# A change to a kernel

A Trainium2 kernel in raw Bass. Each change is traced through the code before it is run; then its result is given, and at the end why.

## The inputs

From the reference program:

~~~python
kernel_name = 'mk_seq_postln_d1_jaxref_r8_30e129'
~~~

The reference program's inputs, by name, type and shape:

~~~text
L0_attn_x: float32 [16, 512, 128]
L0_attn_w_qkv: float32 [128, 384]
L0_attn_b_qkv: float32 [384]
L0_attn_w_proj: float32 [128, 128]
L0_attn_b_proj: float32 [128]
L0_ffn_attn_nw: float32 [128]
L0_ffn_attn_nb: float32 [128]
L0_ffn_wg: float32 [128, 8]
L0_ffn_inter_w: float32 [8, 128, 512]
L0_ffn_inter_b: float32 [8, 512]
L0_ffn_output_w: float32 [8, 512, 128]
L0_ffn_output_b: float32 [8, 128]
L0_ffn_res_inter_w: float32 [128, 512]
L0_ffn_res_inter_b: float32 [512]
L0_ffn_res_output_w: float32 [512, 128]
L0_ffn_res_output_b: float32 [128]
L0_ffn_res_coef: float32 [128, 2]
~~~

## The kernel

This version passes the check below. Parts that the changes do not touch are left out, as marked.

~~~python
from contextlib import ExitStack
import concourse.bass as bass
from concourse import mybir
F32 = mybir.dt.float32
F32R = mybir.dt.float32r
BF16 = mybir.dt.bfloat16
U32 = mybir.dt.uint32
ALU = mybir.AluOpType
ACT = mybir.ActivationFunctionType
AX = mybir.AxisListType
P = 128
LN_EPS = 1e-5
GATE_LN_EPS = 1e-12
def build(nc, x_tok, x_T, w_attn, b_proj, small, inter_w, output_w, res_w, res_out_w, consts, out):
    NB, T, D = x_tok.shape
    J = T // P
    E, _, I = inter_w.shape
    IC = I // P
    S = NB * T
    CAP = max(4, -(-S // E))
    TPE = CAP // T
    NG = E + 2
    assert D == P and J == 4 and TPE == 2 and NB % 2 == 0
    slots_dram = nc.dram_tensor("slots_dram", [S, D], F32).ap()
    moe_dram = nc.dram_tensor("moe_dram", [S + 1, D], F32).ap()
    MS = 4
# ... lines 27 to 34 left out
    with ExitStack() as ctx:
        def sb(name, shape, dt=F32):
            return ctx.enter_context(nc.sbuf_tensor(name, shape, dt))
        def sem(name):
            return ctx.enter_context(nc.semaphore(name))
# ... lines 40 to 71 left out
        psum = [ctx.enter_context(nc.psum_tensor(f"bank{i}", [P, 512], F32)) for i in range(8)]
# ... lines 73 to 88 left out
        NT = E * TPE
# ... lines 90 to 104 left out
        back2_done = sem("back2_done")
        def wait(eng, s, n):
            if not isinstance(n, int) or n > 0:
                eng.wait_ge(s, n)
        EARLY = 2
        assert NB > 4 + EARLY
        def res_high(act, b, u):
            wait(act, in2_done, IC * (b - 1))
            act.activation(xH[:, u:u + 1], kept[:, bass.ds(b, 1), 1], ACT.Copy).then_inc(xH_ready, 1)
        def res_low(ve, b, u):
            ve.wait_ge(xH_ready, b + 1)
            wait(ve, in2_done, IC * (b - 1))
            ve.tensor_tensor(xL[:, u:u + 1], kept[:, bass.ds(b, 1), 1], xH[:, u:u + 1].bitcast(F32),
                             ALU.subtract).then_inc(xL_ready, 1)
        def res_up(pe, b, u, c):
            if c == 0:
                pe.wait_ge(xL_ready, b + 1)
            wait(pe, h2_ready, IC * (b - 1) + c + 1)
            q = slice(c * P, (c + 1) * P)
            pe.matmul(psum[c][:], resH[:, q], xH[:, u], start=True, stop=False)
            pe.matmul(psum[c][:], resL[:, q], xH[:, u], start=False, stop=False)
            pe.matmul(psum[c][:], resH[:, q], xL[:, u], start=False, stop=True).then_inc(in2_done, 1)
        def res_gelu(act, b, u, c):
            act.wait_ge(in2_done, IC * b + c + 1)
            wait(act, out2_done, b - 1)
            act.activation(h2[:, u, c], psum[c][:], ACT.Gelu_apprx_tanh, bias=res_bias[:, c:c + 1])\
                .then_inc(h2_ready, 1)
        def res_down(pe, b, u, c):
            if c == 0:
                wait(pe, rT_ready, b - 1)
            pe.wait_ge(h2_ready, IC * b + c + 1)
            mm = pe.matmul(psum[4 + 3 * u][:], res_out[:, c], h2[:, u, c], start=(c == 0), stop=(c == IC - 1))
            if c == IC - 1:
                mm.then_inc(out2_done, 1)
        def res_outT(act, b, u):
            act.wait_ge(out2_done, b + 1)
            wait(act, back2_done, b - 1)
            act.activation(rT[:, u], psum[4 + 3 * u][:], ACT.Identity, bias=res_obcol).then_inc(rT_ready, 1)
# ... lines 143 to 147 left out
        def load_tile(sp, t, u):
            wait(sp, sT_done, t - 1)
            sp.dma_start(s_in[:, u].rearrange("p j d -> p (j d)"), slots_t[:, bass.ds(t, 1)])\
                .then_inc(s_loaded[u], 16)
# ... lines 152 to 159 left out
        with ExitStack() as c1:
            def sb1(name, shape, dt=F32):
                return c1.enter_context(nc.sbuf_tensor(name, shape, dt))
            def sem1(name):
                return c1.enter_context(nc.semaphore(name))
# ... lines 165 to 235 left out
            xnT_ready = sem1("xnT_ready")
            xn_kept = [sem(f"xn_kept{i}") for i in range(2)]
            logit_done = sem1("logit_done")
            gate_step = sem1("gate_step")
# ... lines 240 to 243 left out
            GS = 12
            SS = 5
            W_DMAS = 3
            LAST = 3
            def real(b):
                return not isinstance(b, int) or 0 <= b < NB
            def schedule(eng, step):
                for i in range(5):
                    step(i, i % 2)
                with eng.Fori(0, (NB - 8) // 2) as n:
                    step(n * 2 + 5, 1)
                    step(n * 2 + 6, 0)
                for i in range(NB - 3, NB + LAST):
                    step(i, i % 2)
            with nc.Block() as block:
                @block.sync
                def _(sp):
                    def load_xt(b, u):
                        wait(sp, xtL_ready, b - 1)
                        sp.dma_start(xt_in[:, u], x_T[:, bass.ds(b * T, T)]).then_inc(xt_loaded[u], 16)
                    def load_x(b, u):
                        wait(sp, xb_ready, b - 1)
                        wait(sp, pv_done, b - 1)
                        sp.dma_start(x_in[:, u].rearrange("p j d -> p (j d)"),
                                     x_tok.rearrange("b (p j) d -> p b (j d)", j=J)[:, bass.ds(b, 1)])\
                            .then_inc(x_loaded[u], 16)
                    sp.dma_start(w_raw[:].rearrange("p n d -> p (n d)"), w_attn).then_inc(w_loaded, 16)
                    load_xt(0, 0)
                    load_xt(1, 1)
                    load_x(0, 0)
                    sp.dma_start(res_raw[:], res_w).then_inc(res_w_loaded, 16)
                    load_xt(2, 0)
                    slots_z = slots_dram.rearrange("(q p m r) d -> q p m (r d)", q=4, p=P, r=I // D)
                    def step(i, u):
                        v = 1 - u
                        if real(i + 3):
                            load_xt(i + 3, v)
                        if real(i + 1):
                            load_x(i + 1, v)
                        if real(i - 2):
                            sp.wait_ge(xnT_ready, i - 1)
                            sp.dma_start(kept[:, bass.ds(i - 2, 1)], xn_both[:, u]).then_inc(xn_kept[u], 16)
                        if isinstance(i, int) and i < 2:
                            sp.wait_ge(zero_set, 1)
                            for q in (2 * i, 2 * i + 1):
                                sp.dma_start(slots_z[q], zero_t[:].rearrange("p (a n) -> p a n", a=1)
                                             .broadcast_to([P, S // (4 * P * (I // D)), I])).then_inc(zeroed, 16)
                            if i == 1:
                                sp.dma_start(moe_dram[S:S + 1, :], zero_t[0:1, 0:D]).then_inc(zeroed, 16)
                    schedule(sp, step)
                    load_weights(sp, 0, 0)
                    load_weights(sp, 1, 1)
                    for k in range(2):
                        sp.wait_ge(xn_kept[k], 16 * NB // 2)
                    for k in range(2):
                        sp.wait_ge(scattered[k], 16 * J * NB // 2)
                    load_tile(sp, 0, 0)
                    load_tile(sp, 1, 1)
                @block.tensor
                def _(pe):
# ... lines 304 to 329 left out
                    def rank(b, u):
                        pe.wait_ge(mask_ready, b + 1)
                        pe.wait_ge(gate_step, GS * b + 1)
                        R = psum[7][:, 0:J * E].rearrange("p (j e) -> p j e", j=J)
# ... lines 334 to 379 left out
                    def step(i, u):
                        v = 1 - u
                        if real(i):
                            scores(i, u)
                        if real(i - 1):
                            values(i - 1, v, range(J - 1))
                        if real(i - 3):
                            rank(i - 3, v)
                        if real(i - 1):
                            values(i - 1, v, (J - 1,))
                        if isinstance(i, int) and i == NB + 1:
                            pe.wait_ge(res_loaded, 16)
                            pe.wait_ge(probT_ready, J * NB)
                            for c in range(IC):
                                res_down(pe, 0, 0, c)
                        if real(i + 1):
                            project(i + 1, v)
                        if real(i - 2):
                            turn_xn(i - 2, u)
                        if isinstance(i, int) and i == NB + 1:
                            res_up(pe, 1, 1, 0)
                        if real(i - 1):
                            out_proj(i - 1, v)
                        if real(i):
                            turn_probs(i, u, (0, 1))
                        if real(i - 2):
                            logits(i - 2, u)
                        if real(i):
                            turn_probs(i, u, (2, 3))
                        if isinstance(i, int) and i == NB:
                            pe.wait_ge(prob_ready, J * NB)
                            for c in range(IC):
                                res_up(pe, 0, 0, c)
                        if isinstance(i, int) and i == NB + 1:
                            for c in range(1, IC - 1):
                                res_up(pe, 1, 1, c)
                    schedule(pe, step)
                    res_up(pe, 1, 1, IC - 1)
                    pe.wait_ge(slot_step, SS * (NB - 1) + 1)
                    for c in range(IC):
                        res_down(pe, 1, 1, c)
                @block.scalar
                def _(act):
                    act.dma_start(vecs[:], small).then_inc(w_loaded, 16)
                    act.dma_start(bproj_row[:], b_proj.rearrange("(a d) -> a d", a=1)).then_inc(w_loaded, 16)
                    act.dma_start(cst[:], consts).then_inc(consts_loaded, 16)
                    act.dma_start(res_out[:], res_out_w.rearrange("(c p) d -> p c d", p=P)).then_inc(res_loaded, 16)
                    def x_high(b, u):
                        act.wait_ge(xt_loaded[u], (b // 2 + 1) * 16)
                        wait(act, scores_done, J * (b - 1))
                        act.activation(xtH[:, u], xt_in[:, u], ACT.Copy).then_inc(xtH_ready, 1)
                    def z_high(b, u):
                        act.wait_ge(z_done, b + 1)
                        wait(act, scores_done, J * (b - 1))
                        act.activation(zH[:, u], psum[0][:], ACT.Identity, bias=c_z[:]).then_inc(zH_ready, 1)
                    def exps(b, u):
                        for j in range(J):
                            act.wait_ge(max_ready, J * b + j + 1)
                            wait(act, t_done, J * (b - 1) + j + 1)
                            if j == 0:
                                wait(act, rinv_ready, b - 1)
                            act.activation(prob[:, j], psum[j][:], ACT.Exp, bias=nmax[:, u, j:j + 1],
                                           accum_out=rsum[:, u, j:j + 1]).then_inc(prob_ready, 1)
                    def normalise(b, u):
                        act.wait_ge(nb_ready, b + 1)
                        wait(act, xnT_done, b - 1)
                        wait(act, xn_kept[u], (b // 2) * 16)
                        wait(act, scattered[u], (b // 2) * 16 * J)
                        for j in range(J):
                            act.activation(xn[:, u, j], r1[:, u, j], ACT.Identity, bias=nb[:, u, j:j + 1],
                                           scale=rs[:, u, 0, j:j + 1]).then_inc(xn_ready, 1)
                    def gate_exp(b, u):
                        act.wait_ge(gate_step, GS * b + 4)
                        wait(act, gate_step, GS * (b - 1))
                        act.activation(gex[:, u], lgd[:], ACT.Exp).then_inc(gex_ready, 1)
                    def o_copy(b, u):
                        act.wait_ge(pv_done, b + 1)
                        wait(act, proj_done, b)
                        act.activation(oT[:], psum[6][:], ACT.Copy).then_inc(oT_ready, 1)
# ... lines 459 to 462 left out
                    def probT_copy(b, u, j):
                        act.wait_ge(t_done, J * b + j + 1)
                        wait(act, pv_done, b - 1)
                        act.activation(probT[:, u, :, j * P:(j + 1) * P],
                                       psum[4 + j % 2][:].rearrange("p (k q) -> p k q", k=J), ACT.Copy)\
                            .then_inc(probT_ready, 1)
                    x_high(0, 0)
                    act.wait_ge(prep, 6)
                    z_high(0, 0)
                    x_high(1, 1)
                    def step(i, u):
                        v = 1 - u
                        if real(i):
                            exps(i, u)
                        if isinstance(i, int) and i == NB + 1:
                            normalise(i - 2, u)
                        if real(i - 3):
                            gate_exp(i - 3, v)
                        if real(i - 2) and not (isinstance(i, int) and i == NB + 1):
                            normalise(i - 2, u)
                        if real(i + 2):
                            x_high(i + 2, u)
                        if real(i - 1):
                            o_copy(i - 1, v)
                        if real(i + 1):
                            z_high(i + 1, v)
                        if real(i - 2):
                            xnT_copy(i - 2, u)
                        if real(i):
                            for j in range(J):
                                probT_copy(i, u, j)
                        if isinstance(i, int) and NB - 1 <= i < NB - 1 + EARLY:
                            act.wait_ge(xn_kept[i - (NB - 1)], 16)
                            res_high(act, i - (NB - 1), i - (NB - 1))
                        if isinstance(i, int) and i == NB:
                            for c in range(IC):
                                res_gelu(act, 0, 0, c)
                        if isinstance(i, int) and i == NB + 1:
                            res_outT(act, 0, 0)
                    schedule(act, step)
                    for c in range(IC):
                        res_gelu(act, 1, 1, c)
                    res_outT(act, 1, 1)
                @block.vector
                def _(ve):
                    ve.memset(ones_b[:], 1.0).then_inc(prep, 1)
                    ve.memset(ones_row[:], 1.0).then_inc(prep, 1)
                    ve.wait_ge(prep_mm, 1)
                    scale = float(D) ** -0.5
                    ve.tensor_scalar(a_f[:], psum[0][:, 0:D], scale, None, ALU.mult).then_inc(prep, 1)
                    ve.wait_ge(prep, 3)
                    ve.tensor_copy(aH[:], a_f[:]).then_inc(prep, 1)
                    ve.wait_ge(prep, 4)
                    ve.tensor_tensor(aL[:], a_f[:], aH[:].bitcast(F32), ALU.subtract).then_inc(prep, 1)
                    ve.wait_ge(prep_mm, 4)
                    ve.tensor_scalar(c_z[:], psum[1][:, 0:1], scale, None, ALU.mult).then_inc(prep, 1)
                    ve.tensor_copy(w_vp[:], psum[2][:, 0:D]).then_inc(prep, 1)
                    ve.tensor_copy(b_vp[:], psum[3][:, 0:D]).then_inc(prep, 1)
                    ve.wait_ge(consts_loaded, 16)
                    ve.tensor_copy(ident_b[:], ident).then_inc(prep, 1)
                    ve.tensor_copy(upper_b[:], cst[:, P:2 * P]).then_inc(prep, 1)
                    ve.memset(tsum[:, 0], 0.0).then_inc(prep_w, 1)
                    ve.wait_ge(prep_w, 1)
                    ve.wait_ge(prep, 6)
                    def z_low(b, u):
                        ve.wait_ge(zH_ready, b + 1)
                        wait(ve, scores_done, J * (b - 1))
                        ve.scalar_tensor_tensor(zL[:, u], psum[0][:], c_z[:], zH[:, u].bitcast(F32),
                                                ALU.add, ALU.subtract).then_inc(zL_ready, 1)
                    def row_max(b, u, j):
                        ve.wait_ge(scores_done, J * b + j + 1)
# ... lines 534 to 541 left out
                    def slots_and_coefs(b, u):
                        s0, g0 = SS * b, GS * b
                        R = psum[7][:, 0:J * E].rearrange("p (j e) -> p j e", j=J)
# ... lines 545 to 569 left out
                    def slot_coef(b, u):
                        ve.wait_ge(gate_step, GS * (b + 1))
                        ve.scalar_tensor_tensor(coefs(b, 2), loc[:], float(CAP), cg[:, u], ALU.is_lt, ALU.mult)\
                            .then_inc(slot_step, 1)
# ... lines 574 to 577 left out
                    def x_norm(b, u):
                        ve.wait_ge(rinv_ready, b + 1)
                        ve.wait_ge(proj_done, b + 1)
                        ve.wait_ge(xb_ready, b + 1)
                        wait(ve, xn_ready, J * (b - 1))
                        for j in range(J):
                            ve.scalar_tensor_tensor(r1[:, u, j], psum[6][:, j * D:(j + 1) * D], rinv[:, j:j + 1],
                                                    xb[:, u, j], ALU.mult, ALU.add).then_inc(r1_ready, 1)
                        wait(ve, mom_step, MS * b)
                        for j in range(J):
                            ve.wait_ge(r1_ready, J * b + j + 1)
                            ve.bn_stats(stats[:, j], r1[:, u, j]).then_inc(stats_ready, 1)
                        ve.wait_ge(stats_ready, J * (b + 1))
                        wait(ve, nb_ready, b)
                        moments(ve, stats, mom, var, mom_step, MS * b)
                        ve.wait_ge(mom_step, MS * b + MS)
                        wait(ve, s_ready, b - 1)
                        ve.tensor_scalar(vq[:, u, 0:2],
                                         var[:].rearrange("p (a j) -> p a j", a=1).broadcast_to([P, 2, J]),
                                         1.0 + GATE_LN_EPS, GATE_LN_EPS * LN_EPS, ALU.mult, ALU.add)\
                            .then_inc(vq_ready, 1)
                        ve.tensor_scalar(vq[:, u, 2], var[:], LN_EPS, None, ALU.add).then_inc(vq_ready, 1)
                    def coefs(b, n):
                        return coef_all[:, bass.ds(b, 1), :, n]
                    def spread(t, n):
                        return t.rearrange("p (j a) -> p j a", a=1).broadcast_to([P, J, n])
                    def gate(b, u):
                        g0 = GS * b
                        def after(n):
                            ve.wait_ge(gate_step, g0 + n)
                        L = psum[7][:, 0:J * NG].rearrange("p (j e) -> p j e", j=J)
# ... lines 609 to 631 left out
                        ve.tensor_tensor(tsum[:, 1 - u], tsum[:, u], maskb[:, u], ALU.add).then_inc(gate_step, 1)
                    z_low(0, 0)
                    ve.wait_ge(res_w_loaded, 16)
                    ve.tensor_copy(resH[:], res_raw[:]).then_inc(prep_w, 1)
                    ve.wait_ge(prep_w, 2)
                    ve.tensor_tensor(resL[:], res_raw[:], resH[:].bitcast(F32), ALU.subtract).then_inc(prep_w, 1)
                    def step(i, u):
                        v = 1 - u
                        if real(i):
                            row_max(i, u, 0)
                            row_max(i, u, 1)
                        if real(i - 2):
                            norm_bias(i - 2, u)
                        if real(i):
                            row_max(i, u, 2)
                            row_max(i, u, 3)
                        if real(i - 3):
                            gate(i - 3, v)
                            slots_and_coefs(i - 3, v)
                        if real(i - 1):
                            row_sums(i - 1, v)
                        if real(i + 1):
                            z_low(i + 1, v)
                        if real(i - 3):
                            slot_coef(i - 3, v)
                        if real(i - 1):
                            x_norm(i - 1, v)
                        if isinstance(i, int) and NB - 1 <= i < NB - 1 + EARLY:
                            ve.wait_ge(xn_kept[i - (NB - 1)], 16)
                            res_low(ve, i - (NB - 1), i - (NB - 1))
                    schedule(ve, step)
                    ve.wait_ge(slot_step, SS * NB)
                    ve.wait_ge(gate_step, GS * NB)
                @block.gpsimd
                def _(po):
                    po.memset(zero_t[:], 0.0).then_inc(zero_set, 1)
                    po.memset(expo[:, 0:J], -0.5).then_inc(prep_g, 1)
                    po.memset(expo[:, J:2 * J], 0.5).then_inc(prep_g, 1)
                    po.memset(expo[:, 2 * J:3 * J], -0.5).then_inc(prep_g, 1)
                    po.memset(coef_mul[:], 1.0).then_inc(prep_g, 1)
                    po.wait_ge(prep_g, 4)
                    po.memset(coef_mul[:, :, 3], 2.0).then_inc(prep_g, 1)
                    po.wait_ge(w_loaded, 16 * W_DMAS)
                    po.tensor_copy(bv_b[:], b_v.broadcast_to([P, P])).then_inc(prep_g, 1)
                    po.wait_ge(prep_g, 6)
                    def x_low(b, u):
                        po.wait_ge(xtH_ready, b + 1)
                        wait(po, scores_done, J * (b - 1))
                        po.tensor_tensor(xtL[:, u], xt_in[:, u], xtH[:, u].bitcast(F32), ALU.subtract)\
                            .then_inc(xtL_ready, 1)
                    def x_bias(b, u):
                        po.wait_ge(x_loaded[u], (b // 2 + 1) * 16)
                        wait(po, r1_ready, J * (b - 1))
                        po.tensor_tensor(xb[:, u], x_in[:, u],
                                         b_vp[:].rearrange("p (a d) -> p a d", a=1).broadcast_to([P, J, D]),
                                         ALU.add).then_inc(xb_ready, 1)
                    def factors(b, u):
                        po.wait_ge(vq_ready, 2 * b + 2)
                        wait(po, xn_ready, J * (b - 1))
                        po.tensor_tensor(rs[:, u, 0], vq[:, u, 0], expo[:, 0:J], ALU.pow).then_inc(rs_ready, 1)
                        wait(po, s_ready, b - 1)
                        po.tensor_tensor(rs[:, u, 1:3], vq[:, u, 1:3],
                                         expo[:, J:3 * J].rearrange("p (a j) -> p a j", a=2), ALU.pow)\
                            .then_inc(rs_ready, 1)
                        po.wait_ge(rs_ready, 2 * b + 2)
                        po.tensor_tensor(coef_all[:, bass.ds(b, 1), :, 3], rs[:, u, 1], rs[:, u, 2], ALU.mult)\
                            .then_inc(s_ready, 1)
                    x_low(0, 0)
                    x_low(1, 1)
                    po.wait_ge(prep, 8)
                    def step(i, u):
                        v = 1 - u
                        if real(i - 2):
                            factors(i - 2, u)
                        if real(i):
                            x_bias(i, u)
                        if real(i + 2):
                            x_low(i + 2, u)
                        if real(i - 3):
                            if isinstance(i, int) and i == 3:
                                po.wait_ge(zeroed, 80)
                            scatter(po, i - 3, v)
                    schedule(po, step)
                    po.wait_ge(s_ready, NB)
                    po.wait_ge(slot_kept, NB)
        with ExitStack() as c2:
            def sb2(name, shape, dt=F32):
                return c2.enter_context(nc.sbuf_tensor(name, shape, dt))
            def sem2(name):
                return c2.enter_context(nc.semaphore(name))
# ... lines 722 to 750 left out
            def real(t):
                return not isinstance(t, int) or 0 <= t < NT
            def more(e):
                return not isinstance(e, int) or e < E
            def schedule(eng, step):
                for t in range(4):
                    step(t, t // 2, t)
                with eng.Fori(0, (NT - 8) // 4) as n:
                    for k in range(4):
                        step(n * 4 + (4 + k), n * 2 + (2 + k // 2), k)
                for t in range(NT - 4, NT + 2):
                    step(t, t // 2, t % 4)
            with nc.Block() as block:
                @block.sync
                def _(sp):
                    def store(t, u):
                        sp.wait_ge(e_ready, t + 1)
                        sp.dma_start(moe_t[:, bass.ds(t, 1)], e_out[:, u].rearrange("p j d -> p (j d)"))\
                            .then_inc(e_stored[u], 16)
                    def step(t, e, k):
                        if real(t + 2):
                            load_tile(sp, t + 2, k % 2)
                        if k % 2 == 1 and more(e + 2):
                            load_weights(sp, e + 2, k // 2)
                        if real(t - 2):
                            store(t - 2, k % 2)
                    schedule(sp, step)
                @block.tensor
                def _(pe):
                    def turn(t, k):
                        pe.wait_ge(s_loaded[k % 2], (t // 2 + 1) * 16)
                        wait(pe, sT_ready, t)
                        for j in range(J):
                            mm = pe.transpose(psum[6][:, j * P:(j + 1) * P], s_in[:, k % 2, j], ident)
                        mm.then_inc(sT_done, 1)
                    def up(t, e, k, c):
                        w = k // 2
                        if c == 0:
                            pe.wait_ge(sL_ready, t + 1)
                            pe.wait_ge(wiL_ready, e + 1)
                        wait(pe, h_ready, IC * (t - 1) + c + 1)
                        q = slice(c * P, (c + 1) * P)
                        pe.matmul(psum[c][:], wiH[:, w, q], sH[:, k % 2], start=True, stop=False)
                        pe.matmul(psum[c][:], wiL[:, w, q], sH[:, k % 2], start=False, stop=False)
                        pe.matmul(psum[c][:], wiH[:, w, q], sL[:, k % 2], start=False, stop=True).then_inc(in_done, 1)
                    def down(t, e, k, c):
                        w = k // 2
                        if c == 0:
                            pe.wait_ge(woL_ready, e + 1)
                            wait(pe, eT_ready, t)
                        pe.wait_ge(hL_ready, IC * t + c + 1)
                        pe.matmul(psum[4][:], woH[:, w, c], hH[:, k % 2, c], start=(c == 0), stop=False)
                        pe.matmul(psum[4][:], woL[:, w, c], hH[:, k % 2, c], start=False, stop=False)
                        pe.matmul(psum[4][:], woH[:, w, c], hL[:, k % 2, c], start=False, stop=(c == IC - 1))\
                            .then_inc(down_done, 1)
                    def back(t):
                        pe.wait_ge(eT_ready, t + 1)
                        wait(pe, e_ready, t)
                        for j in range(J):
                            mm = pe.transpose(psum[5][:, j * P:(j + 1) * P], eT[:, j * P:(j + 1) * P], ident)
                        mm.then_inc(back_done, 1)
                    turn(0, 0)
                    def step(t, e, k):
                        if real(t + 1):
                            turn(t + 1, (k + 1) % 4)
                        for c in range(IC):
                            if real(t):
                                up(t, e, k, c)
                            if isinstance(t, int) and t == NT:
                                pe.wait_ge(h_ready, IC * (NT - 1) + c + 1)
                                res_up(pe, EARLY, EARLY % 2, c)
                            if real(t - 1):
                                down(t - 1, e if k % 2 else e - 1, (k - 1) % 4, c)
                            if c == 1 and real(t - 2):
                                back(t - 2)
                    schedule(pe, step)
                @block.scalar
                def _(act):
                    def s_norm(t, u):
                        act.wait_ge(sT_done, t + 1)
                        wait(act, sL_ready, t)
                        act.activation(s_f[:], psum[6][:], ACT.Identity, bias=ln_b, scale=ln_w).then_inc(sT_ready, 1)
                    def gelu(t, e, k, c):
                        act.wait_ge(in_done, IC * t + c + 1)
                        if c == 0:
                            act.wait_ge(hb_ready, e + 1)
                        wait(act, hL_ready, IC * (t - 1) + c + 1)
                        act.activation(h[:, c], psum[c][:], ACT.Gelu_apprx_tanh,
                                       bias=hb[:, k // 2, c:c + 1]).then_inc(h_ready, 1)
                    def e_bias(t, w):
                        act.wait_ge(down_done, IC * (t + 1))
                        wait(act, back_done, t)
                        act.activation(eT[:], psum[4][:], ACT.Identity, bias=ob[:, w:w + 1]).then_inc(eT_ready, 1)
                    def e_copy(t, u):
                        act.wait_ge(back_done, t + 1)
                        wait(act, e_stored[u], (t // 2) * 16)
                        act.activation(e_out[:, u].rearrange("p j d -> p (j d)"), psum[5][:], ACT.Copy)\
                            .then_inc(e_ready, 1)
                    s_norm(0, 0)
                    def step(t, e, k):
                        if real(t + 1):
                            s_norm(t + 1, 1 - k % 2)
                        if isinstance(t, int) and t == NT - 1:
                            res_high(act, EARLY, EARLY % 2)
                        if real(t):
                            gelu(t, e, k, 0)
                            gelu(t, e, k, 1)
                        if isinstance(t, int) and t == NT:
                            for c in range(2):
                                res_gelu(act, EARLY, EARLY % 2, c)
                        if real(t - 2):
                            e_copy(t - 2, k % 2)
                        if real(t):
                            gelu(t, e, k, 2)
                            gelu(t, e, k, 3)
                        if isinstance(t, int) and t == NT:
                            res_high(act, EARLY + 1, (EARLY + 1) % 2)
                            for c in range(2, IC):
                                res_gelu(act, EARLY, EARLY % 2, c)
                        if real(t - 1):
                            e_bias(t - 1, (k - 1) % 4 // 2)
                    schedule(act, step)
                @block.gpsimd
                def _(po):
                    def split_out(e, w):
                        po.wait_ge(wo_loaded[w], (e // 2 + 1) * 16)
                        wait(po, down_done, IC * TPE * (e - 1))
                        po.tensor_tensor(woH[:, w], wo_in[:, w], zero_t[:, 0:I].rearrange("p (c d) -> p c d", c=IC), ALU.add).then_inc(woH_ready, 1)
                        po.wait_ge(woH_ready, e + 1)
                        po.tensor_tensor(woL[:, w], wo_in[:, w], woH[:, w].bitcast(F32), ALU.subtract)\
                            .then_inc(woL_ready, 1)
                    split_out(0, 0)
                    split_out(1, 1)
                    with po.Fori(0, (E - 2) // 2) as n:
                        split_out(n * 2 + 2, 0)
                        split_out(n * 2 + 3, 1)
                @block.vector
                def _(ve):
                    def prepare(e, w):
                        ve.wait_ge(wi_loaded[w], (e // 2 + 1) * 16)
                        wait(ve, in_done, IC * TPE * (e - 1))
                        ve.tensor_copy(wiH[:, w], wi_in[:, w]).then_inc(wiH_ready, 1)
                        ve.wait_ge(wiH_ready, e + 1)
                        ve.tensor_tensor(wiL[:, w], wi_in[:, w], wiH[:, w].bitcast(F32), ALU.subtract)\
                            .then_inc(wiL_ready, 1)
                        wait(ve, h_ready, IC * TPE * (e - 1))
                        ve.tensor_copy(hb[:, w:w + 1], e_bcol[:, bass.ds(e, 1)]).then_inc(hb_ready, 1)
                        wait(ve, eT_ready, TPE * (e - 1))
                        ve.tensor_copy(ob[:, w:w + 1], e_obcol[:, bass.ds(e, 1)]).then_inc(ob_ready, 1)
                    def s_split(t, u):
                        ve.wait_ge(sT_ready, t + 1)
                        wait(ve, in_done, IC * (t - 1))
                        ve.tensor_copy(sH[:, u], s_f[:]).then_inc(sH_ready, 1)
                        ve.wait_ge(sH_ready, t + 1)
                        ve.tensor_tensor(sL[:, u], s_f[:], sH[:, u].bitcast(F32), ALU.subtract).then_inc(sL_ready, 1)
                    def h_split(t, u, c):
                        ve.wait_ge(h_ready, IC * t + c + 1)
                        wait(ve, down_done, IC * (t - 2) + c + 1)
                        ve.tensor_copy(hH[:, u, c], h[:, c]).then_inc(hH_ready, 1)
                        ve.wait_ge(hH_ready, IC * t + c + 1)
                        ve.tensor_tensor(hL[:, u, c], h[:, c], hH[:, u, c].bitcast(F32), ALU.subtract)\
                            .then_inc(hL_ready, 1)
                    prepare(0, 0)
                    s_split(0, 0)
                    def step(t, e, k):
                        if real(t + 1):
                            s_split(t + 1, 1 - k % 2)
                        if isinstance(t, int) and NT - 1 <= t <= NT:
                            res_low(ve, EARLY + t - (NT - 1), (EARLY + t - (NT - 1)) % 2)
                        if real(t):
                            for c in range(IC):
                                h_split(t, k % 2, c)
                                if c == 1 and k % 2 == 0 and more(e + 1):
                                    prepare(e + 1, 1 - k // 2)
                    schedule(ve, step)
                    ve.wait_ge(ob_ready, E)
        with ExitStack() as c3:
            def sb3(name, shape, dt=F32):
                return c3.enter_context(nc.sbuf_tensor(name, shape, dt))
            def sem3(name):
                return c3.enter_context(nc.semaphore(name))
            idx = sb3("idx", [P, 2, J], U32)
            gcoef = sb3("gcoef", [P, 2, J])
            coef = sb3("coef", [P, 2, J, 4])
            moe = sb3("moe", [P, 2, J, D])
            y0 = sb3("y0", [P, 2, J, D])
            y1 = sb3("y1", [P, J, D])
            y2 = sb3("y2", [P, 2, J, D])
            st2 = sb3("st2", [P, J, 6])
            mom2 = sb3("mom2", [P, J, 3])
            mean2 = sb3("mean2", [P, 2, J])
            var2 = sb3("var2", [P, J])
            ve2 = sb3("ve2", [P, 2, J])
            rs2 = sb3("rs2", [P, 2, J])
            res = sb3("res", [P, 2, J, D])
            idx_ready = sem3("idx_ready")
            gcoef_ready = sem3("gcoef_ready")
            coef_ready = sem3("coef_ready")
            gathered = [sem3(f"gathered{i}") for i in range(2)]
            y0_ready = sem3("y0_ready")
            y1_ready = sem3("y1_ready")
            y2_ready = sem3("y2_ready")
            st2_ready = sem3("st2_ready")
            mom2_step = sem3("mom2_step")
            mean2_ready = sem3("mean2_ready")
            ve2_ready = sem3("ve2_ready")
            rs2_ready = sem3("rs2_ready")
            res_ready = sem3("res_ready")
            stored = [sem3(f"stored{i}") for i in range(2)]
            out_v = out.rearrange("b (p j) d -> p b (j d)", j=J)
            def real(b):
                return not isinstance(b, int) or 0 <= b < NB
            def late(b, first=EARLY):
                return not isinstance(b, int) or first <= b < NB
            def schedule(eng, step):
                for b in range(EARLY, 4):
                    step(b, b % 2)
                with eng.Fori(0, (NB - 6) // 2) as n:
                    step(n * 2 + 4, 0)
                    step(n * 2 + 5, 1)
                for b in range(NB - 2, NB + 3):
                    step(b, b % 2)
            with nc.Block() as block:
                @block.tensor
                def _(pe):
                    def back(b, u):
                        pe.wait_ge(rT_ready, b + 1)
                        wait(pe, y1_ready, J * (b - 1))
                        for j in range(J):
                            mm = pe.transpose(psum[5 + u][:, j * P:(j + 1) * P], rT[:, u, j * P:(j + 1) * P], ident)
                        mm.then_inc(back2_done, 1)
                    def step(b, u):
                        for c in range(IC):
                            if late(b, EARLY + 1):
                                res_up(pe, b, u, c)
                            if late(b - 1):
                                res_down(pe, b - 1, 1 - u, c)
                            if c == 1 and real(b - 2):
                                back(b - 2, u)
                    schedule(pe, step)
                @block.scalar
                def _(act):
                    def weigh(b, u):
                        act.wait_ge(gcoef_ready, b + 1)
                        act.wait_ge(gathered[u], (b // 2 + 1) * 16 * J)
                        wait(act, y1_ready, J * (b - 1))
                        for j in range(J):
                            act.activation(y0[:, u, j], moe[:, u, j], ACT.Copy, scale=gcoef[:, u, j:j + 1])\
                                .then_inc(y0_ready, 1)
                    def step(b, u):
                        for c in range(IC):
                            if late(b, EARLY + 1):
                                res_gelu(act, b, u, c)
                        if isinstance(b, int) and b == EARLY + 1:
                            weigh(0, 0)
                        if late(b - 1):
                            res_outT(act, b - 1, 1 - u)
                        if late(b + 2):
                            res_high(act, b + 2, u)
                        if real(b - 2) and not (isinstance(b, int) and b == EARLY):
                            weigh(b - 2, u)
                    schedule(act, step)
                @block.gpsimd
                def _(po):
                    def index(b, u):
                        wait(po, gathered[u], (b // 2) * 16 * J)
                        po.tensor_copy(idx[:, u:u + 1], slot_all[:, bass.ds(b, 1)]).then_inc(idx_ready, 1)
                    def gcoefs(b, u):
                        po.tensor_tensor(gcoef[:, u:u + 1], coef_all[:, bass.ds(b, 1), :, 2],
                                         coef_mul[:, :, 0].rearrange("p (a j) -> p a j", a=1), ALU.mult)\
                            .then_inc(gcoef_ready, 1)
                    def coefs(b, u):
                        wait(po, y2_ready, J * (b - 1))
                        po.tensor_tensor(coef[:, u:u + 1], coef_all[:, bass.ds(b, 1)],
                                         coef_mul[:].rearrange("p (a j) n -> p a j n", a=1), ALU.mult)\
                            .then_inc(coef_ready, 1)
                    def gather(b, u):
                        for j in range(J):
                            po.indirect_dma_start(out=moe[:, u, j], out_offset=None, in_=moe_dram,
                                                  in_offset=bass.IndirectOffsetOnAxis(ap=idx[:, u, j:j + 1], axis=0),
                                                  bounds_check=S, oob_is_err=False).then_inc(gathered[u], 16)
                    def factor(b, u):
                        po.wait_ge(ve2_ready, b + 1)
                        wait(po, res_ready, J * (b - 1))
                        po.tensor_tensor(rs2[:, u], ve2[:, u], expo[:, 0:J], ALU.pow).then_inc(rs2_ready, 1)
                    index(0, 0)
                    index(1, 1)
                    coefs(0, 0)
                    po.wait_ge(idx_ready, 2)
                    for k in range(2):
                        po.wait_ge(e_stored[k], 16 * NT // 2)
                    gcoefs(0, 0)
                    gather(0, 0)
                    gcoefs(1, 1)
                    gather(1, 1)
                    def step(b, u):
                        if real(b):
                            index(b, u)
                        if real(b - 1):
                            coefs(b - 1, 1 - u)
                        if real(b):
                            po.wait_ge(idx_ready, b + 1)
                            po.wait_ge(y0_ready, J * (b - 1))
                            gcoefs(b, u)
                            gather(b, u)
                        if real(b - 2):
                            factor(b - 2, u)
                    schedule(po, step)
                @block.vector
                def _(ve):
                    def total(b, u):
                        ve.wait_ge(back2_done, b + 1)
                        ve.wait_ge(y0_ready, J * (b + 1))
                        ve.wait_ge(coef_ready, b + 1)
                        wait(ve, y2_ready, J * b)
                        for j in range(J):
                            ve.scalar_tensor_tensor(y1[:, j], psum[5 + u][:, j * D:(j + 1) * D], coef[:, u, j, 0:1],
                                                    y0[:, u, j], ALU.mult, ALU.add).then_inc(y1_ready, 1)
                        wait(ve, res_ready, J * (b - 1))
                        for j in range(J):
                            ve.wait_ge(y1_ready, J * b + j + 1)
                            ve.scalar_tensor_tensor(y2[:, u, j], kept[:, bass.ds(b, 1), 0, j * D:(j + 1) * D],
                                                    coef[:, u, j, 3:4], y1[:, j],
                                                    ALU.mult, ALU.add).then_inc(y2_ready, 1)
                        wait(ve, mean2_ready, b)
                        for j in range(J):
                            ve.wait_ge(y2_ready, J * b + j + 1)
                            ve.bn_stats(st2[:, j], y2[:, u, j]).then_inc(st2_ready, 1)
                        ve.wait_ge(st2_ready, J * (b + 1))
                        moments(ve, st2, mom2, var2, mom2_step, MS * b)
                        ve.tensor_scalar(mean2[:, u], mom2[:, :, 0], 0.5, None, ALU.mult).then_inc(mean2_ready, 1)
                        ve.wait_ge(mom2_step, MS * b + MS)
                        wait(ve, rs2_ready, b - 1)
                        ve.tensor_scalar(ve2[:, u], var2[:], LN_EPS, None, ALU.add).then_inc(ve2_ready, 1)
                    def norm(b, u):
                        ve.wait_ge(mean2_ready, b + 1)
                        ve.wait_ge(rs2_ready, b + 1)
                        wait(ve, stored[u], (b // 2) * 16)
                        for j in range(J):
                            ve.tensor_scalar(res[:, u, j], y2[:, u, j], mean2[:, u, j:j + 1], rs2[:, u, j:j + 1],
                                             ALU.subtract, ALU.mult).then_inc(res_ready, 1)
                    def step(b, u):
                        if late(b + 2):
                            res_low(ve, b + 2, u)
                        if real(b - 2):
                            total(b - 2, u)
                        if real(b - 3):
                            norm(b - 3, 1 - u)
                    schedule(ve, step)
                @block.sync
                def _(sp):
                    def step(b, u):
                        if real(b - 3):
                            sp.wait_ge(res_ready, J * (b - 2))
                            sp.dma_start(out_v[:, bass.ds(b - 3, 1)], res[:, 1 - u].rearrange("p j d -> p (j d)"))\
                                .then_inc(stored[1 - u], 16)
                    schedule(sp, step)
                    for k in range(2):
                        sp.wait_ge(stored[k], 16 * NB // 2)
_OUT = (16, 512, 128)
def kernel(**inputs):
    import numpy as np
    import concourse.bacc as bacc
    from concourse.bass_utils import run_bass_kernel_spmd
    a = {k.removeprefix("L0_"): np.asarray(v) for k, v in inputs.items()}
    x = a["attn_x"]
    NB, T, D = x.shape
    P_, J = 128, T // 128
    E, _, I = a["ffn_inter_w"].shape
    w = a["attn_w_qkv"]
# ... lines 1121 to 1124 left out
    consts[:, 2 * P_:] = np.tile(E - np.arange(E), J)
# ... lines 1126 to 1140 left out
    args = {n: nc.dram_tensor(n, v.shape, mybir.dt.from_np(v.dtype), kind="ExternalInput").ap()
            for n, v in arrays.items()}
    out = nc.dram_tensor("out", _OUT, F32, kind="ExternalOutput").ap()
# ... lines 1144 to 1147 left out
~~~

## The check

Each version is built for the chip and then run in the instruction-level simulator with its race detector on. The run must end, and the outputs must be finite and agree with the reference within bounds. A version can fail by a data race, a semaphore race, a deadlock, NaN or inf, wrong values, a read of memory that it has not written, or a refusal by the build. The simulator fills memory that was never written with NaN and refuses most reads of bytes that still belong to an earlier tile. The race detector takes semaphore waits and drains, with what follows from them, as order. Queue order serves between TensorE's matmuls and transposes, except in the row-tile case below; on another engine it does not order a compute instruction's write after an earlier compute instruction's read, whatever the distance. It also counts as data races, when nothing orders them, two engines on one PSUM bank and 32-partition quadrant, reads included; two matmuls from different row tiles of one tiling mode into one bank and quadrant; and two Pool instructions in which different Q7 cores both read or both write the same 16 partitions, the cores being counted from each operand's start partition. A wait on an engine's compute instruction covers its earlier compute instructions. Most reads of SBUF or PSUM bytes last written under another tensor's name are refused, padding included.

## Change 1, to the kernel above

~~~diff
--- before.py
+++ after.py
@@ -418,6 +418,8 @@
                     pe.wait_ge(slot_step, SS * (NB - 1) + 1)
                     for c in range(IC):
                         res_down(pe, 1, 1, c)
+                    for c in range(IC):
+                        res_up(pe, EARLY, EARLY % 2, c)
                 @block.scalar
                 def _(act):
                     act.dma_start(vecs[:], small).then_inc(w_loaded, 16)
@@ -491,9 +493,10 @@
                         if real(i):
                             for j in range(J):
                                 probT_copy(i, u, j)
-                        if isinstance(i, int) and NB - 1 <= i < NB - 1 + EARLY:
-                            act.wait_ge(xn_kept[i - (NB - 1)], 16)
-                            res_high(act, i - (NB - 1), i - (NB - 1))
+                        if isinstance(i, int) and NB - 1 <= i <= NB - 1 + EARLY:
+                            b = i - (NB - 1)
+                            act.wait_ge(xn_kept[b % 2], 16 * (b // 2 + 1))
+                            res_high(act, b, b % 2)
                         if isinstance(i, int) and i == NB:
                             for c in range(IC):
                                 res_gelu(act, 0, 0, c)
@@ -503,6 +506,8 @@
                     for c in range(IC):
                         res_gelu(act, 1, 1, c)
                     res_outT(act, 1, 1)
+                    for c in range(IC):
+                        res_gelu(act, EARLY, EARLY % 2, c)
                 @block.vector
                 def _(ve):
                     ve.memset(ones_b[:], 1.0).then_inc(prep, 1)
@@ -656,9 +661,10 @@
                             slot_coef(i - 3, v)
                         if real(i - 1):
                             x_norm(i - 1, v)
-                        if isinstance(i, int) and NB - 1 <= i < NB - 1 + EARLY:
-                            ve.wait_ge(xn_kept[i - (NB - 1)], 16)
-                            res_low(ve, i - (NB - 1), i - (NB - 1))
+                        if isinstance(i, int) and NB - 1 <= i <= NB - 1 + EARLY:
+                            b = i - (NB - 1)
+                            ve.wait_ge(xn_kept[b % 2], 16 * (b // 2 + 1))
+                            res_low(ve, b, b % 2)
                     schedule(ve, step)
                     ve.wait_ge(slot_step, SS * NB)
                     ve.wait_ge(gate_step, GS * NB)
@@ -818,7 +824,7 @@
                                 up(t, e, k, c)
                             if isinstance(t, int) and t == NT:
                                 pe.wait_ge(h_ready, IC * (NT - 1) + c + 1)
-                                res_up(pe, EARLY, EARLY % 2, c)
+                                res_up(pe, EARLY + 1, (EARLY + 1) % 2, c)
                             if real(t - 1):
                                 down(t - 1, e if k % 2 else e - 1, (k - 1) % 4, c)
                             if c == 1 and real(t - 2):
@@ -851,22 +857,22 @@
                         if real(t + 1):
                             s_norm(t + 1, 1 - k % 2)
                         if isinstance(t, int) and t == NT - 1:
-                            res_high(act, EARLY, EARLY % 2)
+                            res_high(act, EARLY + 1, (EARLY + 1) % 2)
                         if real(t):
                             gelu(t, e, k, 0)
                             gelu(t, e, k, 1)
                         if isinstance(t, int) and t == NT:
                             for c in range(2):
-                                res_gelu(act, EARLY, EARLY % 2, c)
+                                res_gelu(act, EARLY + 1, (EARLY + 1) % 2, c)
                         if real(t - 2):
                             e_copy(t - 2, k % 2)
                         if real(t):
                             gelu(t, e, k, 2)
                             gelu(t, e, k, 3)
                         if isinstance(t, int) and t == NT:
-                            res_high(act, EARLY + 1, (EARLY + 1) % 2)
+                            res_high(act, EARLY + 2, EARLY % 2)
                             for c in range(2, IC):
-                                res_gelu(act, EARLY, EARLY % 2, c)
+                                res_gelu(act, EARLY + 1, (EARLY + 1) % 2, c)
                         if real(t - 1):
                             e_bias(t - 1, (k - 1) % 4 // 2)
                     schedule(act, step)
@@ -916,7 +922,8 @@
                         if real(t + 1):
                             s_split(t + 1, 1 - k % 2)
                         if isinstance(t, int) and NT - 1 <= t <= NT:
-                            res_low(ve, EARLY + t - (NT - 1), (EARLY + t - (NT - 1)) % 2)
+                            b = EARLY + 1 + t - (NT - 1)
+                            res_low(ve, b, b % 2)
                         if real(t):
                             for c in range(IC):
                                 h_split(t, k % 2, c)
@@ -963,11 +970,11 @@
             def late(b, first=EARLY):
                 return not isinstance(b, int) or first <= b < NB
             def schedule(eng, step):
-                for b in range(EARLY, 4):
+                for b in range(EARLY, 6):
                     step(b, b % 2)
-                with eng.Fori(0, (NB - 6) // 2) as n:
-                    step(n * 2 + 4, 0)
-                    step(n * 2 + 5, 1)
+                with eng.Fori(0, (NB - 8) // 2) as n:
+                    step(n * 2 + 6, 0)
+                    step(n * 2 + 7, 1)
                 for b in range(NB - 2, NB + 3):
                     step(b, b % 2)
             with nc.Block() as block:
@@ -981,7 +988,7 @@
                         mm.then_inc(back2_done, 1)
                     def step(b, u):
                         for c in range(IC):
-                            if late(b, EARLY + 1):
+                            if late(b, EARLY + 2):
                                 res_up(pe, b, u, c)
                             if late(b - 1):
                                 res_down(pe, b - 1, 1 - u, c)
@@ -999,15 +1006,16 @@
                                 .then_inc(y0_ready, 1)
                     def step(b, u):
                         for c in range(IC):
-                            if late(b, EARLY + 1):
+                            if late(b, EARLY + 2):
                                 res_gelu(act, b, u, c)
-                        if isinstance(b, int) and b == EARLY + 1:
+                        if isinstance(b, int) and b == EARLY + 2:
                             weigh(0, 0)
+                            weigh(1, 1)
                         if late(b - 1):
                             res_outT(act, b - 1, 1 - u)
-                        if late(b + 2):
+                        if late(b + 2, EARLY + 3):
                             res_high(act, b + 2, u)
-                        if real(b - 2) and not (isinstance(b, int) and b == EARLY):
+                        if real(b - 2) and not (isinstance(b, int) and b < EARLY + 2):
                             weigh(b - 2, u)
                     schedule(act, step)
                 @block.gpsimd
@@ -1090,7 +1098,7 @@
                             ve.tensor_scalar(res[:, u, j], y2[:, u, j], mean2[:, u, j:j + 1], rs2[:, u, j:j + 1],
                                              ALU.subtract, ALU.mult).then_inc(res_ready, 1)
                     def step(b, u):
-                        if late(b + 2):
+                        if late(b + 2, EARLY + 3):
                             res_low(ve, b + 2, u)
                         if real(b - 2):
                             total(b - 2, u)
~~~

### Trace

1. The diff, hunk by hunk.
- PE, block 1 tail: adds `res_up(pe, EARLY, EARLY % 2, c)`, batch 2, half 0, banks 0-3.
- ACT, block 1: `res_high` now runs for i = NB-1..NB+1 (b = 0, 1, 2) and waits on `xn_kept[b % 2]`.
- ACT, block 1 tail: adds `res_gelu` of batch 2 into `h2[:, 0]`.
- VE, block 1: `res_low` for b = 0, 1, 2.
- Block 2: PE `res_up` of batch 3 at t = NT. ACT `res_high` of 3 then 4, and `res_gelu` of 3. VE `res_low` of 3 then 4.
- Block 3 schedule: static steps 2..5, loop of (16-8)//2 = 4 trips for steps 6..13, then 14..18.
- Block 3 PE: `res_up` starts at batch 4.
- Block 3 ACT: `res_gelu` starts at 4; `weigh(0, 0)` and `weigh(1, 1)` both sit in step 4; `res_high` starts at 5; the ordinary `weigh` starts at step 4.
- Block 3 VE: `res_low` starts at 5.

2. Constants: `_OUT` gives NB = 16 and T = 512, so J = 4. Block 2 uses `gelu` c = 0..3, with `psum[c]` next to `down` in `psum[4]`, so IC = 4.

3. Is `kept` batch 2 landed when block 1 reads it? At b = 2 the wait is `xn_kept[0] >= 32`, two DMAs (batches 0 and 2). Could the DMA of batch 4 supply part of that 32? `normalise(4, 0)` waits `xn_kept[0] >= 32` before writing `xn`, and the DMA of batch 4 waits for an `xnT_ready` count that includes batch 4. The producer of that count, `xnT_copy`, is left out, but ACT issues it after `normalise(4)`, so the two DMAs do not overlap.

4. Can `xH[:, 0]` be overwritten for batch 2? `res_high` waits `in2_done >= 4*(2-1) = 4`, all of `res_up(0)`. VE's read of it in `res_low(0)` precedes `xL_ready = 1`, which PE awaited before those matmuls. `res_low(2)` has the same wait of 4 plus `xH_ready >= 3`. PE issues `res_up(0)` at step NB and ACT needs it at NB+1, so no cycle forms.

5. Block 1 tail on PE: `res_up(2, 0, c)` waits `xL_ready >= 3` and `h2_ready >= 4 + c + 1`, so `res_gelu(1)` has left bank c. ACT's `res_gelu(2)` waits `in2_done >= 9 + c` and `out2_done >= 1`; the latter frees `h2[:, 0]` from `res_down(0)`. ACT reaches it after `res_outT(1)`, whose `out2_done >= 2` comes from `res_down(1)`, issued earlier on PE.

6. Does block 2's `up(0)` write banks 0-3 while the trailing `res_gelu(2)` still reads them? `up` waits `sL_ready >= 1`; VE's `s_split(0)` waits `sT_ready >= 1`, incremented by ACT's `s_norm(0)`, which follows the gelus on ACT. A wait on an engine's compute instruction covers its earlier compute instructions, so the chain orders them without relying on the block's exit.

7. Block 2 counts. `res_high(3, 1)` waits `in2_done >= 8`, met. `res_up(3, 1, c)` waits `xL_ready >= 4`, `h2_ready >= 8 + c + 1` (met by the gelus of batch 2) and `h_ready` for bank c. `res_gelu(3)` waits `in2_done >= 13 + c` and `out2_done >= 2`, met. `res_high(4, 0)` and `res_low(4, 0)` wait `in2_done >= 12`, met in block 1. State at the end: `in2_done = 16`, `h2_ready = 16`, `xL_ready = 5`, `out2_done = 2`, `rT_ready = 2`, `back2_done = 0`, `y1_ready = 0`.

8. Block 3, PE by hand.
- Step 2: `back(0, 0)` waits `rT_ready >= 1`; `back2_done` = 1.
- Step 3: `res_down(2, 0, c)` waits `rT_ready >= 1` and `h2_ready >= 9 + c`, met, so `out2_done` = 3. `back(1, 1)` has y1 threshold 4*0 = 0, hence no wait; `back2_done` = 2.
- Step 4, c = 0: `res_up(4, 0, 0)` waits `xL_ready >= 5` and `h2_ready >= 13`, met, and brings `in2_done` to 17; `res_down(3, 1, 0)` runs.
- Step 4, c = 1: `res_up(4, 0, 1)` makes `in2_done` = 18 and `res_down(3, 1, 1)` runs. Then `back(2, 0)` waits `rT_ready >= 3` and `wait(pe, y1_ready, J * (b - 1))`, which is `y1_ready >= 4`.

9. Block 3, ACT by hand.
- Step 2: nothing is issued (`late(2, 4)`, `late(1)` and `late(4, 5)` are false and `weigh` is excluded).
- Step 3: no gelu, no `weigh`. `res_outT(2, 0)` waits `out2_done >= 3` and `back2_done >= 1`, then makes `rT_ready` = 3. `res_high(5, 1)` waits `in2_done >= 16`, met.
- Step 4: the gelu loop comes first. `res_gelu(4, 0, 0)` needs `in2_done >= 17` and c = 1 needs 18, both reached. c = 2 needs `in2_done >= 19`. Only after all four does `weigh(0, 0)` follow.

10. Can anything else supply `y1_ready` = 4? VE step 2 skips `res_low` (`late(4, 5)` is false) and enters `total(0, 0)`, which does `ve.wait_ge(y0_ready, J * (b + 1))`, that is `y0_ready >= 4`, before the y1 instructions. `y0_ready` is incremented only in `weigh`. Its first call is now ACT step 4, after `res_gelu(4, 0, 3)`.

11. Can `in2_done` reach 19 otherwise? Its only increments are the last matmuls of `res_up`. The 19th is `res_up(4, 0, 2)`, which stands behind `back(2, 0)` on PE's queue. The cycle is: PE `back(2)` needs y1 of batch 0; VE `total(0)` needs `weigh(0)`; ACT `weigh(0)` stands behind `res_gelu(4, c = 2)`; that gelu needs `res_up(4, c = 2)`, behind PE `back(2)`. The Trainium skill's "PSUM — Partial Sum Buffer" says that matmuls start and complete in program order, so PE offers no way round.

12. Did the old placement break this ring? It had `weigh(0, 0)` in ACT step 3 after `res_gelu(3)`. In PE step 3 only `back(1)` stands in the way, with threshold 0, so `y0_ready` = 4 came before step 4. In a steady step b, `back(b - 2)` needs y1 of batch b-4, weighed in ACT step b-2. Only the delay to step 4 closes the ring.

13. Remaining places. Pool in block 3 finishes its gathers of batches 0 and 1 before its steps, then stops at `y0_ready >= 4` in step 2, another waiter and no supplier. SP waits for `res_ready`. The new schedule covers steps 2..18 once each with the right parity.

14. The handoffs in blocks 1 and 2 close on semaphores, the trailing gelus included. Block 3 is forecast to stop for ever in step 4: PE at `y1_ready >= 4`, VE at `y0_ready >= 4`, ACT at `in2_done >= 19`. The thresholds are fixed and each has a single kind of producer, so this holds on every schedule, and no earlier fault was found.

Verdict before the run: it deadlocks (chance of passing: 3 in 100).

### Result

The version deadlocked.

~~~text
DeadlockException: Deadlock detected!
simulate(): machine quiescent with 34 timeline(s) still parked — deadlock:
  core 0 I-5044: parked on SemWait { wait: SyncWait { sync_type: semaphore, id: 190, ant_name: Some("y1_ready"), wait_mode: sem_ge_imm, wait_value: Some(4), wait_reg: None }, receive_overhead_ns: 29 }
  core 0 I-5300: parked on SemWait { wait: SyncWait { sync_type: semaphore, id: 118, ant_name: Some("in2_done"), wait_mode: sem_ge_imm, wait_value: Some(19), wait_reg: None }, receive_overhead_ns: 4 }
  core 0 I-5582: parked on SemWait { wait: SyncWait { sync_type: semaphore, id: 189, ant_name: Some("y0_ready"), wait_mode: sem_ge_imm, wait_value: Some(4), wait_reg: None }, receive_overhead_ns: 35 }
  core 0 I-5839: parked on SemWait { wait: SyncWait { sync_type: semaphore, id: 189, ant_name: Som
~~~

## Trying a fix

Trace steps 8 to 11 found this ring: I-5044 at `y1_ready` 4 is `back(2, 0)`, I-5300 at `in2_done` 19 is `res_gelu(4, 0, 2)`, I-5582 at `y0_ready` 4 is `total(0, 0)`. The last line is cut. Both early `weigh` calls must precede ACT step 4.

~~~diff
--- before.py
+++ after.py
@@ -1009,5 +1009,5 @@
                             if late(b, EARLY + 2):
                                 res_gelu(act, b, u, c)
-                        if isinstance(b, int) and b == EARLY + 2:
+                        if isinstance(b, int) and b == EARLY + 1:
                             weigh(0, 0)
                             weigh(1, 1)
~~~

In step 3 `weigh(0, 0)` and `weigh(1, 1)` need only Pool's opening gathers, so `y0_ready` reaches 8 before `res_gelu(4)`. `total(0)` then frees `back(2)`, and `total(1)` frees `back(3)` in step 5. Ordinary weighing still starts with batch 2 in step 4, so each batch is weighed once. The remaining risk is a race in the moved early work that the deadlock hid; the printed waits order its buffers. Chance of passing: 90 in 100.

The patched version passed the check.

The pass confirms that the moved `weigh` calls break the ring, and the patch cures it; the patched version was not run on a chip. "Both early `weigh` calls must precede ACT step 4" is too strong: `weigh(1, 1)` may follow `res_gelu(4)`. Matching I-5582 to `total(0, 0)` is unproven: Pool has an equal wait. The two calls need Pool's opening `gcoefs` as well as its gathers, since `weigh` also waits for `gcoef_ready`. The delay into step 4 is given up; `weigh(0, 0)` before that step's gelus would also do.

## Why change 1 failed

The deciding rule comes from the code: fixed thresholds on in-order streams, so a ring of waits whose only producers stand behind one another never opens. A chip would hang too. The Trainium skill's "Debugging Trainium Hangs" names unsatisfiable semaphore waits as a cause. Before the change, `weigh(0, 0)` in step 3 came ahead of the first `back` with a nonzero threshold.

The trace in hindsight. The forecast was right, and by the real cause. Step 11 decided it by joining the waits into one ring; step 10 supplied the point that `y0_ready` has no producer but `weigh`. Step 12 correctly names what protected the passing kernel. Step 3 rests partly on the left-out `xnT_copy`. The runs settle that block 3 stopped on this ring and that moving the two calls opens it. The handoffs in steps 3 to 7 raised no second fault, and the patched version keeps them unchanged.

To carry over. When a software pipeline's prologue is moved ahead by one batch and a producer call moves to a later step, walk the first static steps of every engine with real semaphore values. Check whether a wait placed in the middle of one engine's chunk loop needs work that another engine issues only after consuming that loop's later chunks.
